# A change to a kernel

A Trainium2 kernel in raw Bass. Each change is traced through the code before it is run; then its result is given, and at the end why.

## The inputs

From the reference program:

~~~python
kernel_name = 'mk_flamingo_gated_d4_seqx_r8_c29ca9'
~~~

The reference program's inputs, by name, type and shape:

~~~text
x: float32 [16, 56, 256]
ctx_512: float32 [16, 1500, 64]
g_xattn: float32 [4]
g_ffn: float32 [4]
L0_xattn_Wq: float32 [256, 256]
L0_xattn_Wkv_expand: float32 [512, 64]
L0_xattn_Wout: float32 [256, 256]
L0_ffn_Wg: float32 [16, 256]
L0_ffn_W1: float32 [16, 176, 256]
L0_ffn_W2: float32 [16, 256, 176]
L0_ffn_W3: float32 [16, 176, 256]
L0_ffn_W1s: float32 [352, 256]
L0_ffn_W2s: float32 [256, 352]
L0_ffn_W3s: float32 [352, 256]
L1_xattn_Wq: float32 [2048, 256]
L1_xattn_w_kc_q: float32 [16, 128, 192]
L1_xattn_w_kc_kv: float32 [16, 128, 64]
L1_xattn_W_qr: float32 [16, 192, 64]
L1_xattn_W_kr: float32 [16, 64, 64]
L1_xattn_Wo: float32 [256, 2048]
L1_ffn_weight: float8_e4m3fn [256, 256]
L1_ffn_weight_scale: float32 []
L1_ffn_input_scale: bfloat16 []
L2_xattn_Wq: float32 [2048, 256]
L2_xattn_w_kc_q: float32 [16, 128, 192]
L2_xattn_w_kc_kv: float32 [16, 128, 64]
L2_xattn_W_qr: float32 [16, 192, 64]
L2_xattn_W_kr: float32 [16, 64, 64]
L2_xattn_Wo: float32 [256, 2048]
L2_ffn_router_w: float32 [256, 8]
L2_ffn_gate_w: float32 [8, 256, 512]
L2_ffn_up_w: float32 [8, 256, 512]
L2_ffn_down_w: float32 [8, 512, 256]
L3_xattn_Wq: float32 [2048, 256]
L3_xattn_w_kc_q: float32 [16, 128, 192]
L3_xattn_w_kc_kv: float32 [16, 128, 64]
L3_xattn_W_qr: float32 [16, 192, 64]
L3_xattn_W_kr: float32 [16, 64, 64]
L3_xattn_Wo: float32 [256, 2048]
L3_ffn_router_w: float32 [16, 256]
L3_ffn_expert_bias: float32 [16]
L3_ffn_gate_proj: float32 [16, 256, 224]
L3_ffn_up_proj: float32 [16, 256, 224]
L3_ffn_down_proj: float32 [16, 224, 256]
~~~

## The kernel

This version passes the check below. Parts that the changes do not touch are left out, as marked.

~~~python
from contextlib import ExitStack
import numpy as np
import concourse.bass as bass
from concourse import mybir
FP32 = mybir.dt.float32
F32R = mybir.dt.float32r
BF16 = mybir.dt.bfloat16
U8 = mybir.dt.uint8
I32 = mybir.dt.int32
ALU = mybir.AluOpType
ACT = mybir.ActivationFunctionType
AX = mybir.AxisListType
B, S, H, L, D = 16, 56, 256, 1500, 64
NH, K, CQ = 16, 128, 192
T = B * S
NT = T // 128
KC = H // 128
HALF = T // 2
NP = NH // 2
KP = 125
NC = L // KP
SB = 500
NS = L // SB
CG = NC // NS
CQH = CQ // 2
EPS = 1e-5
FP8_MAX = 448.0
HH = NH // 2
UNITS = NC
PAIRS = UNITS // 2
# ... lines 31 to 36 stand in the diff
    def mark(self, ins):
        self.n += 1
        ins.then_inc(self.sem, 1)
    def link(self, ins):
        self.mark(ins)
        self.eng.wait_ge(self.sem, self.n)
class Semaphores:
    EACH = 40
    def __init__(self, nc, stack):
        self.sets = [[stack.enter_context(nc.semaphore(f"set{i}_{n}")) for n in range(self.EACH)] for i in range(2)]
        self.used, self.turn = [0, 0], 0
    def start(self):
        self.turn = 1 - self.turn
        self.used[self.turn] = 0
    def take(self):
        n = self.used[self.turn]
        self.used[self.turn] = n + 1
        return self.sets[self.turn][n]
    def clear_earlier(self, sp):
        for sem in self.sets[1 - self.turn][:self.used[1 - self.turn]]:
            sp.sem_clear(sem)
class Stage:
# ... lines 59 to 66 left out
    def sb(self, name, shape, dt=FP32):
        return self.stack.enter_context(self.nc.sbuf_tensor(f"{self.name}_{name}", shape, dt))
    def sem(self, name):
        if not self.started:
            self.started = True
            self.semaphores.start()
        return self.semaphores.take()
# ... lines 74 to 77 left out
def load_inputs(nc, G):
    with Stage(nc, "load") as st:
        loaded, k0_done, tanh_done = st.sem("loaded"), st.sem("k0_done"), st.sem("tanh_done")
        k0 = st.sb("k0", [128, T])
        with nc.Block() as block:
            @block.sync
            def _(sp):
                Stage.semaphores.clear_earlier(sp)
                for dst, src in ((G["x"][:, :, :], G["x_in"]), (G["ident"][:, :], G["ident_in"]),
                                 (G["v0"][:, :, :], G["ctx0N"]), (k0[0:64, :], G["ctx0T"]), (k0[64:128, :], G["ctx0T"]),
                                 (G["gate"][:, 0:4], G["g_xattn"].broadcast_to([128, 4])),
                                 (G["gate"][:, 4:8], G["g_ffn"].broadcast_to([128, 4]))):
                    sp.dma_start(dst, src).then_inc(loaded, 16)
            @block.scalar
            def _(act):
                act.wait_ge(loaded, 112)
                act.activation(G["tanh"][:, :], G["gate"][:, :], ACT.Tanh).then_inc(tanh_done, 1)
            @block.vector
            def _(dve):
                dve.wait_ge(loaded, 112)
                dve.tensor_copy(G["k0"][:, 0, :], k0[:, :]).then_inc(k0_done, 1)
                dve.wait_ge(k0_done, 1)
                dve.tensor_tensor(G["k0"][:, 1, :], k0[:, :], G["k0"][:, 0, :].bitcast(FP32),
                                  ALU.subtract).then_inc(k0_done, 1)
class Rotation:
    def __init__(self, G, st):
        self.G = G
# ... lines 105 to 109 left out
        self.tables = st.sem("tables")
        self.in_n = [st.sem(f"in_n{u}") for u in range(2)]
        self.sin_n, self.cos_n, self.sum_n, self.turned, self.hi_t, self.lo_t = (
            st.sem(n) for n in ("sin_n", "cos_n", "sum_n", "turned", "hi_t", "lo_t"))
# ... lines 114 to 134 left out
    def sines(self, pool, i, m, u, first):
# ... lines 136 to 138 left out
        pool.tensor_tensor(self.cm[:], self.cn[:, u], self.sinN[:, :].unsqueeze(1).broadcast_to([KP, 2, NC * D]),
                           ALU.mult).then_inc(self.sin_n, 1)
    def cosines(self, dve, m, u):
        dve.wait_ge(self.sin_n, m + 1)
        dve.tensor_tensor(self.cn[:, u], self.cn[:, u], self.cosN[:, :].unsqueeze(1).broadcast_to([KP, 2, NC * D]),
                          ALU.mult).then_inc(self.cos_n, 1)
    def sums(self, dve, m, u, first):
# ... lines 146 to 151 left out
        for e in range(2):
            dve.tensor_tensor(cr[:, :, :, e], cn[:, :, :, e], cm[:, :, :, 1 - e], ALU.add).then_inc(self.sum_n, 1)
    def turn(self, pe, m, g, first):
        pe.wait_ge(self.sum_n, 2 * m + 2)
        if not first:
            pe.wait_ge(self.lo_t, 3 * m + g)
        for c in range(CG):
            last = pe.transpose(self.G["PS"][7][:, KP * c:KP * c + KP],
                                self.cr[:, CG * g + c].rearrange("p b d -> p (b d)"), self.G["ident"][0:KP, 0:KP])
        last.then_inc(self.turned, 1)
    def turned_highs(self, act, m, u, g):
# ... lines 163 to 165 left out
        act.activation(self.hi[:, u, SB * g:SB * g + SB], self.G["PS"][7][:, 0:SB], ACT.Copy).then_inc(self.hi_t, 1)
    def turned_lows(self, dve, m, u, g):
        dve.wait_ge(self.hi_t, 3 * m + g + 1)
        o = slice(SB * g, SB * g + SB)
        dve.tensor_tensor(self.lo[:, u, o], self.G["PS"][7][:, 0:SB], self.hi[:, u, o].bitcast(FP32),
                          ALU.subtract).then_inc(self.lo_t, 1)
# ... lines 172 to 188 left out
def normalise(nc, G, name, W=None):
    x, xT, PS, ident = G["x"], G["xT"], G["PS"], G["ident"]
    with Stage(nc, name) as st:
        stats, mv = st.sb("stats", [128, NT, 6]), st.sb("mv", [128, NT, 2])
        ve, sd, r, t = (st.sb(n, [128, NT]) for n in ("ve", "sd", "r", "t"))
        xn = st.sb("xn", [128, NT, H])
        chain, var_ready, sqrt_done, xn_ready, tr_done, copied = (
            st.sem(n) for n in ("chain", "var_ready", "sqrt_done", "xn_ready", "tr_done", "copied"))
        weights_in = st.sem("weights_in")
        with nc.Block() as block:
            @block.sync
            def _(sp):
                Stage.semaphores.clear_earlier(sp)
                if W:
                    W.load(sp, weights_in)
                    W.wait(sp, weights_in)
            @block.vector
            def _(dve):
                c = Count(dve, chain)
                for i in range(NT):
                    c.mark(dve.bn_stats(stats[:, i, :], x[:, i, :]))
                for i in range(NT):
                    dve.wait_ge(chain, i + 1)
                    c.mark(dve.bn_aggr(mv[:, i, :], stats[:, i, :]))
                dve.wait_ge(chain, c.n)
                dve.tensor_scalar(ve[:, :], mv[:, :, 1], EPS, None, ALU.add).then_inc(var_ready, 1)
                dve.wait_ge(sqrt_done, 1)
                c.link(dve.reciprocal(r[:, :], sd[:, :]))
                c.link(dve.tensor_tensor(t[:, :], r[:, :], r[:, :], ALU.mult))
                c.link(dve.tensor_tensor(t[:, :], t[:, :], ve[:, :], ALU.mult))
                c.link(dve.tensor_scalar(t[:, :], t[:, :], -0.5, 1.5, ALU.mult, ALU.add))
                c.link(dve.tensor_tensor(r[:, :], r[:, :], t[:, :], ALU.mult))
                for i in range(NT):
                    dve.tensor_scalar(xn[:, i, :], x[:, i, :], mv[:, i, 0:1], r[:, i:i + 1],
                                      ALU.subtract, ALU.mult).then_inc(xn_ready, 1)
            @block.scalar
            def _(act):
                act.wait_ge(var_ready, 1)
                act.activation(sd[:, :], ve[:, :], ACT.Sqrt).then_inc(sqrt_done, 1)
                for i in range(NT):
                    act.wait_ge(tr_done, i + 1)
                    act.activation(xT[:, :, 128 * i:128 * i + 128],
                                   PS[i][:, 0:256].rearrange("p (k n) -> p k n", k=KC), ACT.Copy).then_inc(copied, 1)
            @block.tensor
            def _(pe):
                for i in range(NT):
                    pe.wait_ge(xn_ready, i + 1)
                    for k in range(KC):
                        last = pe.transpose(PS[i][:, 128 * k:128 * k + 128], xn[:, i, 128 * k:128 * k + 128],
                                            ident[:, :])
                    last.then_inc(tr_done, 1)
def fold_small(nc, G, W, A, Bm):
    PS = G["PS"]
    wq, wk, wv, wo = (W[n] for n in ("wq", "wk", "wv", "wo"))
    with Stage(nc, "fold0") as st:
        a_ready, b_ready, a_done, b_done = (st.sem(n) for n in ("a_ready", "b_ready", "a_done", "b_done"))
        with nc.Block() as block:
            @block.sync
            def _(sp):
                Stage.semaphores.clear_earlier(sp)
            @block.tensor
            def _(pe):
                for g in range(4):
                    for h in range(4 * g, 4 * g + 4):
                        for k in range(KC):
                            o = (k * 4 + h % 4) * D
                            last = pe.matmul(PS[g][:, o:o + D], wq[:, h, 128 * k:128 * k + 128], wk[:, h, :],
                                             start=True, stop=True)
                    last.then_inc(a_ready, 1)
                for g in range(4):
                    for h in range(4 * g, 4 * g + 4):
                        o = h % 4 // 2 * H
                        last = pe.matmul(PS[4 + g][h % 2 * 64:h % 2 * 64 + 64, o:o + H], wv[:, h, :], wo[:, h, :],
                                         start=True, stop=True)
                    last.then_inc(b_ready, 1)
            @block.scalar
            def _(act):
                for g in range(4):
                    act.wait_ge(a_ready, g + 1)
                    act.activation(A[:, :, 4 * g:4 * g + 4, :],
                                   PS[g][:, :].rearrange("p (k h d) -> p k h d", k=KC, h=4),
                                   ACT.Copy).then_inc(a_done, 1)
            @block.vector
            def _(dve):
                for g in range(4):
                    dve.wait_ge(b_ready, g + 1)
                    dve.tensor_copy(Bm[:, 2 * g:2 * g + 2, :],
                                    PS[4 + g][:, :].rearrange("p (h n) -> p h n", h=2)).then_inc(b_done, 1)
def fold_latent(nc, G, l, W, A, Bm, Q=None, N=None):
    PS = G["PS"]
    rotated = Q is not None
    wq, wqr, wkr, wv, wo, wc = (W[n] for n in ("wq", "wqr", "wkr", "wv", "wo", "wc"))
    with Stage(nc, f"fold{l}") as st:
        M = None if rotated else st.sb("M", [K, NH, D])
        Nn = N if rotated else st.sb("N", [CQH, 2, NH, D])
        n_ready, b_ready, m_ready, a_ready = (st.sem(n) for n in ("n_ready", "b_ready", "m_ready", "a_ready"))
        n_done, b_done, m_done, a_high, a_done = (
            st.sem(n) for n in ("n_done", "b_done", "m_done", "a_high", "a_done"))
        with nc.Block() as block:
            @block.sync
            def _(sp):
                Stage.semaphores.clear_earlier(sp)
# ... lines 291 to 333 left out
            def _(act):
                for g in range(4):
                    act.wait_ge(n_ready, g + 1)
                    act.activation(Nn[:, :, 4 * g:4 * g + 4, :],
                                   PS[g][0:CQH, :].rearrange("p (c h d) -> p c h d", c=2, h=4),
                                   ACT.Copy).then_inc(n_done, 1)
                if rotated:
                    for h in range(NH):
                        act.wait_ge(a_ready, h + 1)
                        act.activation(Q[:, 0, h, :, :], PS[h % 4][:, 0:KC * CQ].rearrange("p (k q) -> p k q", k=KC),
                                       ACT.Copy).then_inc(a_high, 1)
                    return
                for g in range(2):
                    act.wait_ge(m_ready, g + 1)
                    act.activation(M[:, 8 * g:8 * g + 8, :], PS[g][:, :].rearrange("p (h d) -> p h d", h=8),
                                   ACT.Copy).then_inc(m_done, 1)
                for g in range(4):
                    act.wait_ge(a_ready, g + 1)
                    act.activation(A[:, :, 4 * g:4 * g + 4, :],
                                   PS[4 + g][:, :].rearrange("p (k h d) -> p k h d", k=KC, h=4),
                                   ACT.Copy).then_inc(a_done, 1)
            @block.vector
            def _(dve):
                for g in range(4):
                    dve.wait_ge(b_ready, g + 1)
                    dve.tensor_copy(Bm[:, 2 * g:2 * g + 2, :],
                                    PS[4 + g][:, :].rearrange("p (h n) -> p h n", h=2)).then_inc(b_done, 1)
                if rotated:
                    for h in range(NH):
                        dve.wait_ge(a_high, h + 1)
                        dve.tensor_tensor(Q[:, 1, h, :, :],
                                          PS[h % 4][:, 0:KC * CQ].rearrange("p (k q) -> p k q", k=KC),
                                          Q[:, 0, h, :, :].bitcast(FP32), ALU.subtract).then_inc(a_done, 1)
QUERY_GROUPS = [(2 * m + o, e) for e in range(2) for m in range(NP // 2) for o in range(2)]
HALF_STORES = NP // 2 * 16
def queries(nc, G, l, A, q_all):
    PS, xT = G["PS"], G["xT"]
    with Stage(nc, f"q{l}") as st:
        q_ready, hi_done, lo_done = (st.sem(n) for n in ("q_ready", "hi_done", "lo_done"))
# ... lines 373 to 375 left out
            def _(pe):
                for n, (p, e) in enumerate(groups):
                    if n >= 4:
                        pe.wait_ge(lo_done, 2 * (n - 3))
                    for k in range(KC):
                        last = pe.matmul(PS[n % 4][:, 0:HALF],
                                         A[:, k, 2 * p:2 * p + 2, :].rearrange("p h d -> p (h d)"),
                                         xT[:, k, HALF * e:HALF * e + HALF], start=k == 0, stop=k == KC - 1)
                    last.then_inc(q_ready, 1)
# ... lines 385 to 389 left out
                def _(sp):
                    Stage.semaphores.clear_earlier(sp)
def store_queries(block, G, l, q_all, groups, lo_done):
    @block.sync
    def _(sp):
        Stage.semaphores.clear_earlier(sp)
        store_groups(sp, G, l, q_all, groups, lo_done)
# ... lines 397 to 416 left out
def split_queries(block, PS, q_all, groups, q_ready, hi_done, lo_done):
# ... lines 418 to 422 left out
    def _(act):
        for n, (p, e) in enumerate(groups):
            act.wait_ge(q_ready, n + 1)
            for odd in range(2):
                src, hi, _ = places(n, p, e, odd)
                act.activation(hi, src, ACT.Copy).then_inc(hi_done, 1)
    @block.vector
    def _(dve):
        for n, (p, e) in enumerate(groups):
            dve.wait_ge(hi_done, 2 * n + 2)
            for odd in range(2):
                src, hi, lo = places(n, p, e, odd)
                dve.tensor_tensor(lo, src, hi.bitcast(FP32), ALU.subtract).then_inc(lo_done, 1)
def rotated_queries(nc, G, Q, N, q_all):
    PS, xT = G["PS"], G["xT"]
    with Stage(nc, "q2") as st:
# ... lines 439 to 441 left out
        x_high, x_split = st.sem("x_high"), st.sem("x_split")
        tables, big_ready, mul_done, rot_done, q_ready, hi_done, lo_done = (
            st.sem(n) for n in ("tables", "big_ready", "mul_done", "rot_done", "q_ready", "hi_done", "lo_done"))
        units = [(p, e, odd) for p, e in QUERY_GROUPS for odd in range(2)]
        with nc.Block() as block:
            @block.sync
            def _(sp):
                Stage.semaphores.clear_earlier(sp)
                sp.dma_start(cos[:, :, :], G["cosQ"]).then_inc(tables, 16)
                sp.dma_start(sin[:, :, :], G["sinQ"]).then_inc(tables, 16)
                store_groups(sp, G, 2, q_all, [(p, e) for p, e, odd in units if not odd], lo_done)
# ... lines 453 to 490 left out
            def _(act):
                act.activation(xh[:, :, :], xT[:, :, :], ACT.Copy).then_inc(x_high, 1)
                for g in range(len(units) // 2):
                    act.wait_ge(q_ready, 2 * g + 2)
                    for odd in range(2):
                        src, hi, _ = places(g, odd)
                        act.activation(hi, src, ACT.Copy).then_inc(hi_done, 1)
# ... lines 498 to 527 left out
            def _(pool):
                for u in range(len(units)):
                    pool.wait_ge(mul_done, 4 * u + 4)
                    pool.tensor_tensor(tc[:, u % 4], tc[:, u % 4], ts[:, u % 2], ALU.add).then_inc(rot_done, 1)
def attend_short(nc, G, q_all, ctxT):
    PS, ident, k0, v0 = G["PS"], G["ident"], G["k0"], G["v0"]
# ... lines 534 to 536 left out
    with Stage(nc, "att0") as st:
# ... lines 538 to 544 left out
        pad_done = st.sem("pad_done")
        mask_in, s_ready, masked, maxed, centred, exp_done, summed, inverted = (
            st.sem(n) for n in ("mask_in", "s_ready", "masked", "maxed", "centred", "exp_done", "summed", "inverted"))
        t_ready, t_copied, o_ready, o_scaled, c_ready, c_copied, placed = (
            st.sem(n) for n in ("t_ready", "t_copied", "o_ready", "o_scaled", "c_ready", "c_copied", "placed"))
# ... lines 550 to 558 left out
        with nc.Block() as block:
            @block.sync
            def _(sp):
                Stage.semaphores.clear_earlier(sp)
                sp.dma_start(mask[:, :, :], G["mask0"]).then_inc(mask_in, 16)
                rot.load_tables(sp)
                def step(i, m, u, first, fresh):
                    rot.load(sp, m, u, fresh)
                    if not first:
                        rot.store_values(sp, m - 1)
                    if not fresh:
                        rot.store_turned(sp, m - 2, u)
                pairs(sp, step)
                rot.store_values(sp, LAST)
                for u in range(2):
                    rot.store_turned(sp, LAST - 1 + u, u)
            @block.tensor
            def _(pe):
# ... lines 577 to 587 left out
                def step(m):
# ... lines 589 to 600 left out
                    for s in range(2):
# ... lines 602 to 608 left out
                        last.then_inc(o_ready, 1)
# ... lines 610 to 630 left out
            def _(dve):
                dve.wait_ge(mask_in, 16)
                dve.wait_ge(rot.tables, 64)
                def step(i, m, u, first, fresh):
                    for s in range(2):
                        n = 2 * m + s + 1
                        dve.wait_ge(s_ready, n)
                        dve.tensor_tensor(p[s], PS[s][:, 0:NT * S].rearrange("p (t k) -> p t k", t=NT),
                                          mask[:, :, :], ALU.add).then_inc(masked, 1)
# ... lines 640 to 642 left out
                        dve.tensor_tensor(p[s], p[s], mx[:, s, :].unsqueeze(2).broadcast_to([128, NT, S]),
                                          ALU.subtract).then_inc(centred, 1)
                    rot.cosines(dve, m, u)
                    for s in range(2):
                        n = 2 * m + s + 1
                        dve.wait_ge(exp_done, n)
                        dve.tensor_reduce(rs[:, s, :], p[s], AX.X, ALU.add).then_inc(summed, 1)
                        dve.wait_ge(summed, n)
                        dve.reciprocal(rs[:, s, :], rs[:, s, :]).then_inc(inverted, 1)
                    if not first:
                        rot.turned_lows(dve, m - 1, 1 - u, 0)
                    for s in range(2):
                        n = 2 * m + s + 1
                        dve.wait_ge(inverted, n)
                        dve.wait_ge(o_ready, n)
                        dve.tensor_tensor(oc[:, s, 0:NT, :], PS[4 + s][:, 0:NT * D].rearrange("p (t d) -> p t d", t=NT),
                                          rs[:, s, :].unsqueeze(2).broadcast_to([128, NT, D]),
                                          ALU.mult).then_inc(o_scaled, 1)
# ... lines 661 to 669 left out
            def _(act):
                def step(i, m, u, first, fresh):
# ... lines 672 to 674 left out
                    for s in range(2):
                        for g, (a, z) in enumerate(((0, W0), (W0, T))):
                            act.wait_ge(t_ready, 2 * (2 * m + s) + g + 1)
                            act.activation(pT[:, s, a:z], PS[2 + g][0:S, 0:z - a], ACT.Copy).then_inc(t_copied, 1)
# ... lines 679 to 691 left out
            def _(pool):
                pool.memset(oc[:, :, NT, :], 0.0).then_inc(pad_done, 1)
                pool.memset(pw[:, :, NT * S:], 0.0).then_inc(pad_done, 1)
                pool.wait_ge(rot.tables, 64)
                def place(m):
                    for s in range(2):
                        pool.wait_ge(c_copied, 2 * (2 * m + s) + 2)
                        for odd in range(2):
                            place_context(pool, ctxT, cT[:, s], (2 * m + s) * S, odd, placed)
                            pool.wait_ge(placed, 2 * (2 * m + s) + odd + 1)
                def step(i, m, u, first, fresh):
                    rot.sines(pool, i, m, u, first)
                    if not first:
                        pool.wait_ge(rot.sin_n, m + 1)
                        place(m - 1)
                pairs(pool, step)
                place(LAST)
def copy_context(act, bank, cT, odd, c_copied):
    n = (NT + 1 - odd) // 2
    tiles = cT.rearrange("p h s -> p (h s)").rearrange("p (t r) -> p t r", r=128)
    act.activation(tiles[:, odd:NT:2, :], bank[64 * odd:64 * odd + D, 0:128 * n].rearrange("p (t r) -> p t r", r=128),
                   ACT.Copy).then_inc(c_copied, 1)
# ... lines 714 to 716 left out
def attend_long(nc, G, l, ctxT):
    PS = G["PS"]
    with Stage(nc, f"att{l}") as st:
# ... lines 720 to 724 left out
        two, acc, one = st.sb("two", [KP, 3, 2, HALF]), st.sb("acc", [KP, 2, 2, HALF]), st.sb("one", [KP, 64])
# ... lines 726 to 728 left out
        kl_in, v_in, m_in, rs_in = ([st.sem(f"{n}{s}") for s in range(2)] for n in ("kl_in", "v_in", "m_in", "rs_in"))
        ones, st_ready, exp_done, pv_done, mx_ready, mx_done, paired, gathered = (
            st.sem(n) for n in ("ones", "st_ready", "exp_done", "pv_done", "mx_ready", "mx_done", "paired", "gathered"))
        nm_ready, nt_ready, high_done, cu_done, sums_ready, sm_done, sum_out, sum_in, inverted, rs_out, placed = (
            st.sem(n) for n in ("nm_ready", "nt_ready", "high_done", "cu_done", "sums_ready", "sm_done", "sum_out",
                                "sum_in", "inverted", "rs_out", "placed"))
        last_inverted, last_placed = st.sem("last_inverted"), st.sem("last_placed")
# ... lines 736 to 755 left out
        with nc.Block() as block:
# ... lines 757 to 813 left out
            def _(pe):
# ... lines 815 to 834 left out
                def turn(s, b):
                    pe.wait_ge(nm_ready, b + 1)
                    if not known(b, 2):
                        pe.wait_ge(sm_done, b - 1)
                    pe.matmul(PS[SUMMED][0:NT, 0:128], nm[:, s % 2, :], G["ident"][:, :],
                              start=True, stop=True).then_inc(nt_ready, 1)
# ... lines 841 to 883 left out
            def _(dve):
# ... lines 885 to 891 left out
                def pair(b, p):
# ... lines 893 to 898 left out
                    dve.tensor_tensor(two[:, p % 3], ex[:, a], ex[:, a + 1], ALU.add).then_inc(paired, 1)
                def invert(s, b):
# ... lines 901 to 903 left out
                    dve.reciprocal(rout[:, s % 2, :], rin[:, s % 2, :]).then_inc(inverted, 1)
# ... lines 905 to 923 left out
                dve.reciprocal(rsb[:, 1, :], PS[SUMMED][:, 0:HALF]).then_inc(last_inverted, 1)
                dve.wait_ge(last_inverted, 1)
                dve.wait_ge(pv_done, UNITS * B)
                dve.tensor_tensor(ctxT[:, :, (B - 1) * S:B * S], PS[WEIGHED][:, 0:HALF].rearrange("p (h s) -> p h s", s=S),
                                  rsb[:, 1, :].rearrange("p (h s) -> p h s", s=S), ALU.mult).then_inc(last_placed, 1)
            @block.scalar
            def _(act):
# ... lines 931 to 938 left out
                def numerators(s, b):
# ... lines 940 to 942 left out
                    act.activation(cu[:, s % 2, :], PS[WEIGHED][:, 0:HALF], ACT.Copy).then_inc(cu_done, 1)
                def row_sums(b):
# ... lines 945 to 947 left out
                    act.activation(sm[:, :], PS[SUMMED][:, 0:HALF], ACT.Copy).then_inc(sm_done, 1)
                def high(s, b):
# ... lines 950 to 952 left out
                    act.activation(nmh[:, s % 2, :], PS[SUMMED][0:NT, 0:128],
                                   ACT.Copy).then_inc(high_done, 1)
# ... lines 955 to 967 left out
            def _(pool):
# ... lines 969 to 971 left out
                pool.memset(one[:, :], 1.0).then_inc(ones, 1)
                def gather(b, n):
                    a = acc[:, b % 2]
                    pool.wait_ge(paired, PAIRS * b + n // 2 * 2 + 2)
                    if n == 1 and b >= 2:
                        pool.wait_ge(sums_ready, b - 1)
                    if n > 1:
                        pool.wait_ge(gathered, GATHERS * b + n - 1)
                    pool.tensor_tensor(a, two[:, 0] if n == 1 else a, two[:, n % 3], ALU.add).then_inc(gathered, 1)
                def place(b):
                    s = b % 2
                    pool.wait_ge(rs_in[s], b // 2 * 32 + 32)
                    pool.wait_ge(cu_done, b + 1)
                    c, r = (m[:, s, :].rearrange("p (h s) -> p h s", s=S) for m in (cu, rsb))
                    pool.tensor_tensor(ctxT[:, :, b * S:b * S + S], c, r, ALU.mult).then_inc(placed, 1)
                pool.wait_ge(ones, 2)
                for b in range(B):
                    for n in range(1, PAIRS if b < B - 1 else PAIRS - 2):
                        gather(b, n)
# ... lines 991 to 999 stand in the diff
                Stage.semaphores.clear_earlier(sp)
                if l == 0:
                    sp.wait_ge(G["kvn_out"], B // 2 * 32)
                    for u in range(2):
# ... lines 1004 to 1020 stand in the diff
        wr, tie = st.sb("wr", [128, KC, E]), st.sb("tie", [128, E * E])
        bias = st.sb("bias", [128, E])
        lg, e, key = st.sb("lg", [128, NT, E]), st.sb("e", [128, NT, E]), st.sb("key", [128, NT, E])
        gt, eq = st.sb("gt", [128, NT, E * E]), st.sb("eq", [128, NT, E * E])
        rank, z = st.sb("rank", [128, NT, E]), st.sb("z", [128, NT])
        comb, combT = st.sb("comb", [128, NT, rows]), st.sb("combT", [rows, T])
        in_w, lg_ready, to_exp, exp_done, chain, comb_ready, tr_ready, tr_copied, stored = (
            st.sem(n) for n in ("in_w", "lg_ready", "to_exp", "exp_done", "chain", "comb_ready", "tr_ready",
                                "tr_copied", "stored"))
        loads = [(wr[:, :, :], G[f"L{l}_router"]), (tie[:, :], G[f"tie{E}"])]
        if kind == "renormalised":
            loads.append((bias[:, :], G["L3_bias"].broadcast_to([128, E])))
        with nc.Block() as block:
            @block.sync
            def _(sp):
                Stage.semaphores.clear_earlier(sp)
                for dst, src in loads:
                    sp.dma_start(dst, src).then_inc(in_w, 16)
                sp.wait_ge(tr_copied, 2)
                halves = ((0, E), (E, rows)) if rows > E else ((0, E // 2), (E // 2, E))
                for a, z in halves:
                    sp.dma_start(G["comb"][a:z, :], combT[a:z, :]).then_inc(stored, 16)
                sp.wait_ge(stored, 32)
            @block.tensor
            def _(pe):
                pe.wait_ge(in_w, 16 * len(loads))
                for t in range(NT):
                    for k in range(KC):
                        last = pe.matmul(PS[0][:, t * E:t * E + E], xT[:, k, 128 * t:128 * t + 128], wr[:, k, :],
                                         start=k == 0, stop=k == KC - 1)
                last.then_inc(lg_ready, 1)
                pe.wait_ge(comb_ready, 1)
                for t in range(NT):
                    last = pe.transpose(PS[1 + t // 4][0:rows, t % 4 * 128:t % 4 * 128 + 128], comb[:, t, :],
                                        ident[:, :])
                    if t in (3, NT - 1):
                        last.then_inc(tr_ready, 1)
            @block.scalar
            def _(act):
                act.wait_ge(to_exp, 1)
                act.activation(e[:, :, :], (lg if kind == "sigmoid" else e)[:, :, :], ACT.Exp,
                               scale=-1.0 if kind == "sigmoid" else 1.0).then_inc(exp_done, 1)
                for g, (a, b) in enumerate(((0, 512), (512, T))):
                    act.wait_ge(tr_ready, g + 1)
                    act.activation(combT[:, a:b], PS[1 + g][0:rows, 0:b - a], ACT.Copy).then_inc(tr_copied, 1)
            @block.vector
            def _(dve):
                c = Count(dve, chain)
# ... lines 1069 to 1072 left out
                if kind == "renormalised":
                    c.link(dve.tensor_tensor(lg[:, :, :], logits, bias[:, :].unsqueeze(1).broadcast_to(wide), ALU.add))
                else:
                    c.link(dve.tensor_copy(lg[:, :, :], logits))
                if kind == "sigmoid":
                    dve.engine_nop().then_inc(to_exp, 1)
                    dve.wait_ge(exp_done, 1)
                    c.link(dve.tensor_scalar(e[:, :, :], e[:, :, :], 1.0, None, ALU.add))
                    c.link(dve.reciprocal(e[:, :, :], e[:, :, :]))
                    values = e
                else:
                    c.link(dve.tensor_reduce(z[:, :], lg[:, :, :], AX.X, ALU.max))
                    dve.tensor_tensor(e[:, :, :], lg[:, :, :], z[:, :].unsqueeze(2).broadcast_to(wide),
                                      ALU.subtract).then_inc(to_exp, 1)
# ... lines 1087 to 1092 left out
                dve.wait_ge(chain, c.n)
                c.link(dve.tensor_tensor(eq[:, :, :], eq[:, :, :], tie[:, :].unsqueeze(1).broadcast_to([128, NT, E * E]),
                                         ALU.mult))
                c.link(dve.tensor_tensor(gt[:, :, :], gt[:, :, :], eq[:, :, :], ALU.add))
# ... lines 1097 to 1104 left out
                if kind == "sigmoid":
                    dve.tensor_tensor(comb[:, :, 0:E], e[:, :, :], rank[:, :, :], ALU.mult).then_inc(comb_ready, 1)
# ... lines 1107 to 1111 left out
                dve.tensor_tensor(comb[:, :, 0:E], key[:, :, :], z[:, :].unsqueeze(2).broadcast_to(wide),
                                  ALU.mult).then_inc(comb_ready, 1)
def experts(nc, G, l, chunks, group_rows, groups_per_expert, W):
    PS, xT, x, ident = G["PS"], G["xT"], G["x"], G["ident"]
    GU = 2 * KC * 128
    groups = 128 // group_rows
    with Stage(nc, f"moe{l}") as st:
# ... lines 1119 to 1125 left out
        w_in = [st.sem(f"w_in{s}") for s in range(2)]
        cb_in = [st.sem(f"cb_in{s}") for s in range(2)]
        x_high, x_split, gu_high, gu_split, d_high, d_split = (
            st.sem(n) for n in ("x_high", "x_split", "gu_high", "gu_split", "d_high", "d_split"))
        gu_ready, silu_done, comb_done, h_made, h_high, h_split, d_done = (
            st.sem(n) for n in ("gu_ready", "silu_done", "comb_done", "h_made", "h_high", "h_split", "d_done"))
        o_copied, tr_ready, x_done = (st.sem(n) for n in ("o_copied", "tr_ready", "x_done"))
        weights_in = st.sem("weights_in")
# ... lines 1134 to 1145 left out
        with nc.Block() as block:
# ... lines 1147 to 1167 left out
            def _(pe):
# ... lines 1169 to 1203 left out
                for t in range(NT):
                    if t == 0:
                        pe.wait_ge(o_copied, 2 * KC)
                    if t >= 4:
                        pe.wait_ge(x_done, t - 3)
# ... lines 1209 to 1213 left out
            def _(act):
                def gu_part(i, s):
                    act.wait_ge(w_in[s], i * 16 + 16)
                    act.activation(w[:, s, 0, 0:GU], raw[:, s, 0:GU], ACT.Copy).then_inc(gu_high, 1)
                def d_part(i, s):
                    act.activation(w[:, s, 0, GU:], raw[:, s, GU:], ACT.Copy).then_inc(d_high, 1)
                def chunk(i, s, first, more):
                    c = 2 * i + s
                    for e in range(2):
# ... lines 1223 to 1232 left out
                        act.activation(h[:, s, 0, e, :], hf[:, e, :], ACT.Copy).then_inc(h_high, 1)
                gu_part(0, 0)
                act.activation(xs[:, 0], xT[:, :, :], ACT.Copy).then_inc(x_high, 1)
# ... lines 1236 to 1238 left out
                for e in range(2):
                    act.activation(oT[:, 0, HALF * e:HALF * e + HALF], PS[4 + e][:, 0:HALF],
                                   ACT.Copy).then_inc(o_copied, 1)
            @block.gpsimd
            def _(pool):
                def chunk(i, s, first, more):
                    pool.wait_ge(cb_in[s], i * 32 + 32)
                    for e in range(2):
                        n = 2 * (2 * i + s) + e
                        pool.wait_ge(silu_done, n + 1)
                        pool.tensor_tensor(sc[:, e, :], sg[:, e, :], cb[:, s, HALF * e:HALF * e + HALF],
                                           ALU.mult).then_inc(comb_done, 1)
                emit(pool, chunk)
            @block.vector
            def _(dve):
                def gu_part(c, s):
                    dve.wait_ge(gu_high, c + 1)
                    dve.tensor_tensor(w[:, s, 1, 0:GU], raw[:, s, 0:GU], w[:, s, 0, 0:GU].bitcast(FP32),
                                      ALU.subtract).then_inc(gu_split, 1)
                def d_part(c, s):
                    dve.wait_ge(d_high, c + 1)
                    dve.tensor_tensor(w[:, s, 1, GU:], raw[:, s, GU:], w[:, s, 0, GU:].bitcast(FP32),
                                      ALU.subtract).then_inc(d_split, 1)
                def chunk(i, s, first, more):
                    c = 2 * i + s
                    for e in range(2):
                        n = 2 * c + e
                        dve.wait_ge(comb_done, n + 1)
                        dve.tensor_tensor(hf[:, e, :], PS[2 * e + 1][:, 0:HALF], sc[:, e, :],
                                          ALU.mult).then_inc(h_made, 1)
# ... lines 1269 to 1271 left out
                        dve.tensor_tensor(h[:, s, 1, e, :], hf[:, e, :], h[:, s, 0, e, :].bitcast(FP32),
                                          ALU.subtract).then_inc(h_split, 1)
                gu_part(0, 0)
                dve.wait_ge(x_high, 1)
                dve.tensor_tensor(xs[:, 1], xT[:, :, :], xs[:, 0].bitcast(FP32), ALU.subtract).then_inc(x_split, 1)
# ... lines 1277 to 1281 left out
                for t in range(NT):
                    dve.wait_ge(tr_ready, t + 1)
                    dve.scalar_tensor_tensor(x[:, t, :], PS[t % 4][:, 0:H], G["tanh"][:, 4 + l:5 + l], x[:, t, :],
                                             ALU.mult, ALU.add).then_inc(x_done, 1)
def quantised_linear(nc, G, W):
    PS, xT, x = G["PS"], G["xT"], G["x"]
    with Stage(nc, "fp8") as st:
# ... lines 1289 to 1294 left out
        weights_in, in_w, chain, w_ready, q_ready, o_ready, x_done = (
            st.sem(n) for n in ("weights_in", "in_w", "chain", "w_ready", "q_ready", "o_ready", "x_done"))
        with nc.Block() as block:
            @block.sync
            def _(sp):
                Stage.semaphores.clear_earlier(sp)
                sp.dma_start(w8[:, :, :], G["L1_w8"]).then_inc(in_w, 16)
                sp.dma_start(s16[:, :], G["L1_in_scale"].broadcast_to([128, 1])).then_inc(in_w, 16)
                sp.dma_start(ws[:, :], G["L1_w_scale"].broadcast_to([128, 1])).then_inc(in_w, 16)
                W.load(sp, weights_in)
                W.wait(sp, weights_in)
            @block.vector
            def _(dve):
                c = Count(dve, chain)
                dve.wait_ge(in_w, 48)
                c.link(dve.tensor_copy(sf[:, :], s16[:, :]))
                c.link(dve.reciprocal(rs[:, :], sf[:, :]))
                c.link(dve.tensor_tensor(sw[:, :], sf[:, :], ws[:, :], ALU.mult))
                c.link(dve.tensor_tensor(sw[:, :], sw[:, :], G["tanh"][:, 5:6], ALU.mult))
                c.link(dve.tensor_scalar(y[:, :, :], xT[:, :, :], rs[:, :], FP8_MAX, ALU.mult, ALU.min))
                c.link(dve.tensor_scalar(y[:, :, :], y[:, :, :], -FP8_MAX, None, ALU.max))
                c.link(dve.tensor_scalar(step[:, :, :].bitcast(I32), y[:, :, :].bitcast(I32), 0x7F800000, None,
                                         ALU.bitwise_and))
                c.link(dve.tensor_scalar(step[:, :, :], step[:, :, :], 2.0 ** -6, 1.5 * 2.0 ** 20, ALU.max, ALU.mult))
                c.link(dve.tensor_tensor(y[:, :, :], y[:, :, :], step[:, :, :], ALU.add))
                dve.tensor_tensor(q[:, :, :], y[:, :, :], step[:, :, :], ALU.subtract).then_inc(q_ready, 1)
                c.link(dve.tensor_copy(wi[:, :, :], w8[:, :, :]))
                c.link(dve.tensor_scalar(wm[:, :, :], wi[:, :, :], 0x7F, 20, ALU.bitwise_and, ALU.logical_shift_left))
                c.link(dve.tensor_scalar(wm[:, :, :], wm[:, :, :], 0x40000000, None, ALU.bitwise_or))
                c.link(dve.tensor_scalar(wv[:, :, :], wm[:, :, :].bitcast(FP32), 2.0 ** -8, None, ALU.mult))
                c.link(dve.tensor_scalar(w2[:, :, :], wv[:, :, :], 2.0, -2.0 ** -6, ALU.mult, ALU.add))
                c.link(dve.tensor_tensor(wv[:, :, :], wv[:, :, :], w2[:, :, :], ALU.min))
                c.link(dve.tensor_scalar(wi[:, :, :], wi[:, :, :], 0x80, None, ALU.bitwise_and))
                c.link(dve.tensor_scalar(w2[:, :, :], wi[:, :, :], -1.0 / 64, 1.0, ALU.mult, ALU.add))
                dve.tensor_tensor(wb[:, :, :], wv[:, :, :], w2[:, :, :], ALU.mult).then_inc(w_ready, 1)
                for t in range(NT):
                    dve.wait_ge(o_ready, t + 1)
                    dve.scalar_tensor_tensor(x[:, t, :], PS[t][:, 0:H], sw[:, :], x[:, t, :],
                                             ALU.mult, ALU.add).then_inc(x_done, 1)
            @block.tensor
            def _(pe):
                pe.wait_ge(q_ready, 1)
                pe.wait_ge(w_ready, 1)
                for t in range(NT):
                    for k in range(KC):
                        last = pe.matmul(PS[t][:, 0:H], q[:, k, 128 * t:128 * t + 128], wb[:, k, :],
                                         start=k == 0, stop=k == KC - 1)
                    last.then_inc(o_ready, 1)
# ... lines 1343 to 1353 left out
def program(nc, G, out):
    with ExitStack() as stack:
        def sb(name, shape, dt=FP32):
            return stack.enter_context(nc.sbuf_tensor(name, shape, dt))
# ... lines 1358 to 1363 left out
        G["x"], G["xT"] = sb("x", [128, NT, H]), sb("xT", [128, KC, T])
        G["ident"], G["gate"], G["tanh"] = sb("ident", [128, 128]), sb("gate", [128, 8]), sb("tanh", [128, 8])
        G["PS"] = Banks(stack.enter_context(nc.psum_tensor("banks", [128, 8 * 512], FP32)))
        Stage.semaphores = Semaphores(nc, stack)
        G["qk_in"] = [stack.enter_context(nc.semaphore(f"qk_in{s}")) for s in range(4)]
        G["q_out"] = [stack.enter_context(nc.semaphore(f"q_out{e}")) for e in range(2)]
        G["kvn_out"] = stack.enter_context(nc.semaphore("kvn_out"))
        G["kvt_out"] = [stack.enter_context(nc.semaphore(f"kvt_out{u}")) for u in range(2)]
        for l in range(4):
            attention(nc, G, l)
        feed_forward(nc, G, 3, None)
        with Stage(nc, "store") as st:
            stored = st.sem("stored")
            with nc.Block() as block:
                @block.sync
                def _(sp):
                    Stage.semaphores.clear_earlier(sp)
# ... lines 1381 to 1387 stand in the diff
        E, top, kind, rows, width = MOE[l]
        group_rows = np.gcd(width, 128).item()
        route(nc, G, l, E, top, kind, rows)
        experts(nc, G, l, CHUNKS[l], group_rows, width // group_rows, W)
def attention(nc, G, l):
    with Stage(nc, f"keep{l}") as keep:
        Bm = keep.sb("B", [128, NP, H])
        if l == 0:
            G["k0"], G["v0"] = keep.sb("k0", [128, 2, T], F32R), keep.sb("v0", [S, B, D])
            load_inputs(nc, G)
        else:
            G["kh"], G["qt"] = keep.sb("kh", [128, 4, L], F32R), keep.sb("qt", [128, 4, NH * S], F32R)
            G["top"], G["nm"] = keep.sb("top", [128, 2, NT, NS]), keep.sb("nm", [128, 2, NT])
            G["nmh"] = keep.sb("nmh", [NT, 2, 128], F32R)
        with Stage(nc, f"mats{l}") as st:
            if l == 2:
                Q, N = st.sb("Q", [128, 2, NH, KC, CQ], F32R), st.sb("N", [CQH, 2, NH, D])
            else:
                A = st.sb("A", [128, KC, NH, D])
            with Stage(nc, f"weights{l}") as weights:
                W = FoldWeights(G, weights, l)
                if l:
                    feed_forward(nc, G, l - 1, W)
                normalise(nc, G, f"norma{l}", None if l else W)
# ... lines 1412 to 1438 left out
def laid_out(i):
# ... lines 1440 to 1445 left out
    a = {
        "x_in": c(i["x"].reshape(NT, 128, H).transpose(1, 0, 2)),
# ... lines 1448 to 1459 left out
    HD = H // NH
    wkv = i["L0_xattn_Wkv_expand"]
    a["L0_wq"] = c(i["L0_xattn_Wq"].reshape(NH, HD, H).transpose(1, 0, 2))
# ... lines 1463 to 1502 left out
    arrays, G = {}, {}
    for name, a in laid_out({k: np.asarray(v) for k, v in inputs.items()}).items():
        arrays[f"{name}_dram"] = a
        G[name] = nc.dram_tensor(f"{name}_dram", a.shape, mybir.dt.from_np(a.dtype), kind="ExternalInput").ap()
# ... lines 1507 to 1510 left out
~~~

## The check

Each version is built for the chip and then run in the instruction-level simulator with its race detector on. The run must end, and the outputs must be finite and agree with the reference within bounds. A version can fail by a data race, a semaphore race, a deadlock, NaN or inf, wrong values, a read of memory that it has not written, or a refusal by the build. The simulator fills memory that was never written with NaN and refuses most reads of bytes that still belong to an earlier tile.

## Change 1, to the kernel above

~~~diff
--- before.py
+++ after.py
@@ -31,6 +31,7 @@
 RING = 4
 PIECES = NS * NT
 PARTS = ((0, 0), (0, 1), (1, 0))
+NORMALISED = (0, 1, 3)
 class Count:
     def __init__(self, eng, sem):
         self.eng, self.sem, self.n = eng, sem, 0
@@ -991,9 +992,14 @@
                         if n == 3 and b:
                             place(b - 1)
 def project_out(nc, G, l, Bm, ctxT):
-    PS, x = G["PS"], G["x"]
+    PS, x, xT, ident = G["PS"], G["x"], G["xT"], G["ident"]
+    follows = l in NORMALISED
     with Stage(nc, f"out{l}") as st:
-        o_ready, x_done = st.sem("o_ready"), st.sem("x_done")
+        stats, mv = st.sb("stats", [128, NT, 6]), st.sb("mv", [128, NT, 2])
+        ve, sd, r, t2 = (st.sb(n, [128, NT]) for n in ("ve", "sd", "r", "t"))
+        xn = st.sb("xn", [128, NT, H])
+        o_ready, x_done, chain, var_ready, sqrt_done, xn_ready, tr_done, copied = (
+            st.sem(n) for n in ("o_ready", "x_done", "chain", "var_ready", "sqrt_done", "xn_ready", "tr_done", "copied"))
         with nc.Block() as block:
             @block.sync
             def _(sp):
@@ -1004,17 +1010,63 @@
                         sp.wait_ge(G["kvt_out"][u], B // 4 * 32)
             @block.tensor
             def _(pe):
+                def turn(t):
+                    pe.wait_ge(xn_ready, t + 1)
+                    if t >= 2:
+                        pe.wait_ge(copied, t - 1)
+                    for k in range(KC):
+                        o = (t % 2 * KC + k) * 128
+                        last = pe.transpose(PS[7][:, o:o + 128], xn[:, t, 128 * k:128 * k + 128], ident[:, :])
+                    last.then_inc(tr_done, 1)
                 for t in range(NT):
                     for h in range(NP):
                         last = pe.matmul(PS[t][:, 0:H], ctxT[:, h, 128 * t:128 * t + 128], Bm[:, h, :],
                                          start=h == 0, stop=h == NP - 1)
                     last.then_inc(o_ready, 1)
+                    if follows and t >= 2:
+                        turn(t - 2)
+                if follows:
+                    turn(NT - 2)
+                    turn(NT - 1)
             @block.vector
             def _(dve):
+                c = Count(dve, chain)
                 for t in range(NT):
+                    one = slice(t, t + 1)
                     dve.wait_ge(o_ready, t + 1)
                     dve.scalar_tensor_tensor(x[:, t, :], PS[t][:, 0:H], G["tanh"][:, l:l + 1], x[:, t, :],
                                              ALU.mult, ALU.add).then_inc(x_done, 1)
+                    if not follows:
+                        continue
+                    dve.wait_ge(x_done, t + 1)
+                    c.link(dve.bn_stats(stats[:, t, :], x[:, t, :]))
+                    c.link(dve.bn_aggr(mv[:, t, :], stats[:, t, :]))
+                    dve.tensor_scalar(ve[:, one], mv[:, t, 1:2], EPS, None, ALU.add).then_inc(var_ready, 1)
+                    dve.wait_ge(sqrt_done, t + 1)
+                    c.link(dve.reciprocal(r[:, one], sd[:, one]))
+                    c.link(dve.tensor_tensor(t2[:, one], r[:, one], r[:, one], ALU.mult))
+                    c.link(dve.tensor_tensor(t2[:, one], t2[:, one], ve[:, one], ALU.mult))
+                    c.link(dve.tensor_scalar(t2[:, one], t2[:, one], -0.5, 1.5, ALU.mult, ALU.add))
+                    c.link(dve.tensor_tensor(r[:, one], r[:, one], t2[:, one], ALU.mult))
+                    dve.tensor_scalar(xn[:, t, :], x[:, t, :], mv[:, t, 0:1], r[:, one],
+                                      ALU.subtract, ALU.mult).then_inc(xn_ready, 1)
+            @block.scalar
+            def _(act):
+                if not follows:
+                    return
+                def copy(t):
+                    act.wait_ge(tr_done, t + 1)
+                    o = t % 2 * KC * 128
+                    act.activation(xT[:, :, 128 * t:128 * t + 128],
+                                   PS[7][:, o:o + KC * 128].rearrange("p (k n) -> p k n", k=KC), ACT.Copy
+                                   ).then_inc(copied, 1)
+                for t in range(NT):
+                    act.wait_ge(var_ready, t + 1)
+                    act.activation(sd[:, t:t + 1], ve[:, t:t + 1], ACT.Sqrt).then_inc(sqrt_done, 1)
+                    if t >= 3:
+                        copy(t - 3)
+                for t in range(NT - 3, NT):
+                    copy(t)
 def route(nc, G, l, E, top, kind, rows):
     PS, xT, ident = G["PS"], G["xT"], G["ident"]
     with Stage(nc, f"route{l}") as st:
@@ -1381,7 +1433,8 @@
                     sp.dma_start(out, G["x"][:, :, :]).then_inc(stored, 16)
                     sp.wait_ge(stored, 16)
 def feed_forward(nc, G, l, W):
-    normalise(nc, G, f"normf{l}")
+    if l not in NORMALISED:
+        normalise(nc, G, f"normf{l}")
     if l == 1:
         quantised_linear(nc, G, W)
     else:
~~~

### Trace

1. The diff, hunk by hunk.
- Hunk 1 adds `NORMALISED = (0, 1, 3)`.
- Hunk 2, `project_out`: new SBUF tensors `stats`, `mv`, `ve`, `sd`, `r`, `t2`, `xn`; new semaphores `chain`, `var_ready`, `sqrt_done`, `xn_ready`, `tr_done`, `copied`; names `xT`, `ident`.
- Hunk 3: TensorE gains `turn(t)`, transposes into `PS[7]`; VectorE gains a per-tile normalisation chain; ScalarE gains a block with per-tile Sqrt and `copy(t)` from `PS[7]` into `xT`.
- Hunk 4: `feed_forward` drops `normalise(nc, G, f"normf{l}")` for l = 0, 1, 3.

2. Constants. T = 16·56 = 896, NT = 7, KC = 2, NP = 8. The projection matmuls use `PS[0]` to `PS[6]`, so `PS[7]` is free of them. The stage takes 8 semaphores against `EACH = 40`. The new SBUF is about 7.5 KiB per partition (`xn` is 7·256·4 = 7168 bytes); the allocations of lines 1412 to 1438 are left out, so no total can be formed.

3. Bounds in `PS[7]`. `o = (t % 2 * KC + k) * 128` gives columns 0 and 128 for even t, 256 and 384 for odd t, ending at 512, the size of one bank. `copy(t)` reads `o = t % 2 * 256`, 256 columns, the same half. Both halves lie in one bank, on all 128 partitions.

4. Order of each queue.
- TensorE: mm(0), mm(1), mm(2), turn(0), mm(3), turn(1), mm(4), turn(2), mm(5), turn(3), mm(6), turn(4), turn(5), turn(6).
- ScalarE: sqrt(0), sqrt(1), sqrt(2), sqrt(3), copy(0), sqrt(4), copy(1), sqrt(5), copy(2), sqrt(6), copy(3), copy(4), copy(5), copy(6).
- VectorE, tile t: waits `o_ready >= t+1`, raises `var_ready` to t+1, waits `sqrt_done >= t+1`, raises `xn_ready` to t+1.

5. Does the lag of three on ScalarE close a cycle with the lag of two on TensorE? The waits in `turn(t)` are `xn_ready >= t+1` and, for t ≥ 2, `copied >= t-1`, that is copy(t-2).
- turn(0) needs VectorE tile 0, which needs mm(0) and sqrt(0): met. turn(1) likewise needs tile 1.
- turn(2) needs copy(0). That stands behind sqrt(3), which needs `var_ready >= 4`, so mm(3). mm(3) precedes turn(2). Met.
- turn(3) needs copy(1), behind sqrt(4), needing mm(4), which precedes turn(3). VectorE reaches tile 4 after sqrt(3), already past. copy(1) needs `tr_done >= 2`, from turn(1). Met.
- turn(4) needs copy(2), behind sqrt(5), mm(5): earlier on the queue. turn(5) needs copy(3), behind sqrt(6), mm(6): earlier. turn(6) needs `copied >= 5`, copy(4), needing turn(4). Met.
- sqrt(t+1) stands behind copy(t-3), which needs turn(t-3), whose needs reach only tile t-2.
No cycle exists; the stage ends with `tr_done` = 7, `copied` = 7.

6. The same bytes of `PS[7]`. turn(t) overwrites the half that copy(t-2) read; `pe.wait_ge(copied, t - 1)` orders them: turn(2) waits for 1 = copy(0), turn(6) for 5 = copy(4). copy(t) waits `tr_done >= t+1`, raised on the second transpose, `last.then_inc(tr_done, 1)`. A transpose is a matmul, and the Trainium skill, "TensorE: Matmul & The Clock Gate", states that matmuls start and end in program order, so that increment covers both. Address by address the pair is ordered. Each of these semaphores has one incrementing engine.

7. The same bank, other half: can ScalarE read `PS[7]` while TensorE writes it? copy(t) is ordered after turn(t) and before turn(t+2). The relation to turn(t+1) is open to test.
- copy(0) needs `tr_done >= 1` and follows sqrt(3) on its queue, so it follows mm(3) and the first part of VectorE tile 3. turn(1) follows mm(3) and needs `xn_ready >= 2`; it has no wait on `copied`. copy(0) has no wait on `tr_done >= 2`. Neither depends on the other. In time turn(1) probably finishes sooner, but no semaphore says so.
- Middle: turn(3) writes columns 256 to 511 after `copied >= 2`; copy(2) reads columns 0 to 255 after `tr_done >= 3` and sqrt(5). sqrt(5) depends on mm(5), which precedes turn(3), so it carries no knowledge of turn(3). Unordered.
- Tail: turn(5) is released by `copied >= 4`, the completion of copy(3). The next ScalarE instruction is copy(4), needing only `tr_done >= 5`, which turn(4) gave earlier. `xn_ready >= 6` came from tile 5, before tile 6's `var_ready`, hence before copy(3). So the end of copy(3) lets turn(5) write columns 256 to 511 just as copy(4) reads columns 0 to 255. The same repeats for turn(6) against copy(5).
The Trainium skill, "PSUM — Partial Sum Buffer", states that two engines on one bank and quadrant at once collide even at disjoint columns, and that guarding must go by bank and quadrant, not by address. The removed `normalise` gave each tile its own bank `PS[i]`. Here the guard is by address only, and the conflict is real for l = 0, 1 and 3.

8. VectorE chain. `bn_stats` reads `x[:, t, :]` after `dve.wait_ge(x_done, t + 1)`. `bn_aggr` and the `ve` write each follow a `c.link`. The reciprocal waits `sqrt_done >= t+1`; Sqrt read `ve` after `var_ready`, which also orders the later VectorE read of `ve[:, one]`, through `sqrt_done`. The final `tensor_scalar` follows the link on `r`. Each tile has its own column, so nothing is reused. Operands match those of `normalise`, narrowed to one column, fp32 in SBUF, starting at partition 0. VectorE touches only `PS[t]`, t ≤ 6, after `o_ready`, while TensorE has moved to another bank. This chain holds.

9. The removed block and `xT`. `normf{l}` took with it stage-internal waits and one `clear_earlier`; every printed stage begins with its own. `xT` is now written in `out{l}`, columns 128t to 128t+127 for t = 0 to 6, all 896, from the same updated `x`. TensorE in this stage reads `ctxT` and `Bm`, not `xT`. Its next readers are `quantised_linear` (l = 1) and `route`/`experts` (l = 0, 3). For l = 2 `follows` is false, ScalarE returns at once, and `normf2` still runs. The call of `project_out` lies in left-out lines, as does the end-of-stage code of `Stage`. On the printed lines the values are unchanged.

10. Weighing. Bounds, deadlock, the VectorE chain and the values close. One fault stands: TensorE's write of one half of `PS[7]` and ScalarE's read of the other half have no order on any schedule, first at turn(1) against copy(0) in `out0`, and they overlap in time at turn(5) against copy(4). The residual doubt is whether the detector tracks PSUM by bank rather than by byte; the check names a bank conflict among its races. The forecast is a data race on bank 7 in the first `project_out`.

Verdict before the run: it fails with a data race (chance of passing: 17 in 100).

### Result

The version failed with a data race.

~~~text
PsumBankConflict: PSUM bank conflict (core 0): Activation READ(banks) and the earlier PE WRITE(banks) both use PSUM bank 7, partitions 0-31, and nothing orders them: the earlier instruction is PE instruction #738 and engine Activation is only synchronized with PE instructions through #736.
Prior Instruction I-2158 :  PE Matmult out=[dt.float32@banks_set+3968:[[4096, 128], [1, 128]]] in=[dt.float32@ident_set:[[128, 128], [1, 128]], dt.float32@out0_xn_set+384:[[1792, 128], [1, 128]]] start_tensor_calc=True stop_tensor_calc=True is_transpose=True tile_size=(128, 128) tile_position=(0, 0)  update:S[set0_6]++1
Current Instruction I-2356 : ACT Activation wait:S[set0_6]>=1 out=[dt.float32@xT_set:[[1792, 128], [896, 2], [1, 128]]] in=[dt.float32@banks_set+3584:[[4096, 128], [1, 256]], 0, 1, 0] func=ActivationFunctionType.Copy  update:S[set0_7]++1
~~~

## Trying a fix

Step 7 found this: Activation's `copy(0)`, waiting `S[set0_6]>=1`, reads bank 7 unordered with `turn(1)`'s transpose, PE #738; its wait covers PE only through #736. Each tile needs its own bank. `PS[t]` serves: `xn_ready >= t+1` follows VectorE's read of it.

~~~diff
--- before.py
+++ after.py
@@ -1013,9 +1013,7 @@
                 def turn(t):
                     pe.wait_ge(xn_ready, t + 1)
-                    if t >= 2:
-                        pe.wait_ge(copied, t - 1)
                     for k in range(KC):
-                        o = (t % 2 * KC + k) * 128
-                        last = pe.transpose(PS[7][:, o:o + 128], xn[:, t, 128 * k:128 * k + 128], ident[:, :])
+                        o = k * 128
+                        last = pe.transpose(PS[t][:, o:o + 128], xn[:, t, 128 * k:128 * k + 128], ident[:, :])
                     last.then_inc(tr_done, 1)
                 for t in range(NT):
@@ -1057,7 +1055,6 @@
                 def copy(t):
                     act.wait_ge(tr_done, t + 1)
-                    o = t % 2 * KC * 128
                     act.activation(xT[:, :, 128 * t:128 * t + 128],
-                                   PS[7][:, o:o + KC * 128].rearrange("p (k n) -> p k n", k=KC), ACT.Copy
+                                   PS[t][:, 0:KC * 128].rearrange("p (k n) -> p k n", k=KC), ACT.Copy
                                    ).then_inc(copied, 1)
                 for t in range(NT):
~~~

Bank t now passes from `mm(t)` to VectorE, `turn(t)` and `copy(t)`, each behind a semaphore, and is not reused in the stage. Removing the `copied` wait only loosens the queues. The remaining risk is that `xn` may occupy SBUF that the stores awaited through `kvn_out` and `kvt_out` still read. Placement rests on left-out lines, and the first run reported nothing there before its stop. Passing is likely. Chance of passing: 80 in 100.

The patched version passed the check.

The pass confirms the per-tile banks in the simulator; the patched version was not run on a chip. The patch cures the fault and gives up no part of the change. "its wait covers PE only through #736" is false: `S[set0_6]>=1` covers PE only through turn(0), and #736, mm(3)'s last matmul, is known through sqrt(3). "Each tile needs its own bank" overstates: a wait could order a shared one. The `xn` placement worry guessed at left-out lines; the check reported no race there.

## Why change 1 failed

The deciding rule is from the Trainium skill, "PSUM — Partial Sum Buffer": two engines on one bank and quadrant at once collide even at disjoint columns, with error 1004 and wrong reads. A chip would be harmed where the two accesses overlap (not run). Before the change, the separate `normalise` stage put each tile's transposes in its own `PS[i]`, so no `copy` shared a bank with a later tile's transposes.

The trace in hindsight. The forecast was right. Step 7 decided it: its first bullet names turn(1) against copy(0), the pair in the message. One clause of step 10 is false: the check as printed does not name a bank conflict among its races; it names a data race and a semaphore race, and only the message names the bank. The result settles the doubt of step 10: the simulator reports a conflict of bank and partitions although the columns are disjoint. The tail pairs of step 7, turn(5) against copy(4) and turn(6) against copy(5), are the same fault; the run stopped before showing them, and the patched version lacks them. Steps 2 and 9 rested on left-out lines (space total, `Stage` end, the call of `project_out`); the build and the patched version's pass settle these for the simulator.

To carry over. When a change puts the accesses of two engines in one PSUM bank and quadrant, as this one does with two column halves, check that each access of one engine is ordered against each access of the other, at disjoint columns as well, since waits on the same addresses do not order the bank and quadrant.
